# A change to a kernel

A Trainium2 kernel in Tile for eight cores. Each change is traced through the code before it is run; then its result is given, and at the end why.

## The inputs

From the reference program:

~~~python
kernel_name = 'mk_xattn_seq_d1_seqx_r2_51e4e8'
~~~

The reference program's inputs, by name, type and shape, before any split over the cores:

~~~text
x: bfloat16 [4, 2048, 640]
ctx_768: bfloat16 [4, 154, 384]
L0_xattn_Wq: bfloat16 [640, 640]
L0_xattn_Wk: bfloat16 [384, 640]
L0_xattn_Wv: bfloat16 [384, 640]
L0_xattn_Wq_ca: bfloat16 [4, 640]
L0_xattn_Wk_ca: bfloat16 [384, 640]
L0_xattn_Wv_ca: bfloat16 [384, 640]
L0_xattn_Wout: bfloat16 [640, 640]
L0_xattn_b_out: bfloat16 [640]
~~~

## The kernel

This version passes the check below.

~~~python
import ml_dtypes
import numpy as np
from concourse import mybir, bass
from concourse.libnrt import PhysicalAddress, get_dma_mask_from_physical, logical_to_physical_core_id
BATCH = ("core_a", "core_b")
F32 = mybir.dt.float32
BF = mybir.dt.bfloat16
ALU = mybir.AluOpType
AX = mybir.AxisListType
ACTF = mybir.ActivationFunctionType
H, NH, D, SK, CAD, S = 640, 8, 80, 150, 384, 2048
SC = float(1.0 / np.sqrt(80.0))
CQ = 193
PAIRS = [(j, h) for j in range(5) for h in range(NH) if max(128 * j, D * h) < min(128 * j + 128, D * h + D)]
JH = [[h for (jj, h) in PAIRS if jj == j] for j in range(5)]
JOFF = [PAIRS.index((j, JH[j][0])) for j in range(5)]
def input_shard_spec():
    return {"x": (BATCH, None, None), "ctx_768": (BATCH, None, None)}
def _consts():
    p = np.arange(128)
    m = np.zeros((128, 5, 8), np.float32)
    for j in range(5):
        for h in range(8):
            v = 128 * j + p - D * h
            m[:, j, h] = (v >= 0) & (v < D)
    mask2 = np.stack([((p // 4) % 8) == h for h in range(8)], 1).astype(np.float32)
    sel = np.zeros((128, 128), np.float32)
    for t in range(4):
        sel[t] = (p % 4) == t
    cb = np.concatenate([np.eye(128, dtype=np.float32), sel, m.reshape(128, 40), mask2], 1).astype(ml_dtypes.bfloat16)
    idx = np.linspace(0, CAD - 1, S).astype(np.int64)
    e = np.zeros((2, 98, 1024), np.float32)
    for half in range(2):
        for t in range(1024):
            w = t // 512
            c = idx[1024 * half + t] - 191 * half - 95 * w
            e[half, c, t] = 1.0
    return cb, e.astype(ml_dtypes.bfloat16)
def kernel(tc, ins, outs):
    nc = tc.nc
    out = outs[0]
    x, ctx = ins["x"], ins["ctx_768"]
    W = {k: ins["L0_xattn_" + k][:] if k == "b_out" else ins["L0_xattn_" + k][:, :] for k in ("Wq", "Wk", "Wv", "Wq_ca", "Wk_ca", "Wv_ca", "Wout", "b_out")}
    cb, e = _consts()
    id_d = nc.inline_tensor(np.eye(128, dtype=np.float32), name="const_i")
    cb_d = nc.inline_tensor(cb, name="const_b")
    e_d = nc.inline_tensor(e, name="const_e")
    pid = nc.sync.partition_id()
    half = nc.sync.snap(pid % 2)
    big = tc.sbuf_pool(name="big", bufs=1)
    work = tc.sbuf_pool(name="work", bufs=2)
    psA = tc.psum_pool(name="psA", bufs=2)
    psB = tc.psum_pool(name="psB", bufs=3)
    psU = tc.psum_pool(name="psU", bufs=1)
    with big as bp, work as wp, psA as pa, psB as pb, psU as pu:
        T = lambda shape, dt, name: bp.tile(shape, dt, name=name)
        NT = 8
        y = [T([128, H], BF, f"y{i}") for i in range(NT)]
        EN = mybir.EngineType
        early = tc.sbuf_pool(name="early", bufs=1)
        ep = early.__enter__()
        T2 = lambda shape, dt, name: ep.tile(shape, dt, name=name)
        ctx1 = T2([128, CAD], BF, "ctx1")
        ctx2 = T2([26, CAD], BF, "ctx2")
        can = T2([4, CAD], BF, "can")
        wqca = T2([4, H], BF, "wqca")
        cbt = T([128, cb.shape[1]], BF, "cbt")
        et = T([98, 1024], BF, "et")
        xT = T2([128, 5, S], BF, "xT")
        wq = T2([128, 5, H], BF, "wq")
        wqT = T2([128, 5, H], BF, "wqT")
        wk = T2([128, 3, H], BF, "wk")
        wv = T2([128, 3, H], BF, "wv")
        wkca = T2([128, 3, H], BF, "wkca")
        wvca = T2([128, 3, H], BF, "wvca")
        wo = T([128, 5, H], BF, "wo")
        xb = T([128, NT, H], BF, "xb")
        bb = T([128, H], BF, "bb")
        wz = T2([128, 512], BF, "wz")
        def wload(eng, t, w):
            eng.dma_start(out=t[:], in_=w.rearrange("(k p) f -> p k f", p=128))
        tok0 = [half * 1024, half * 1024 + 512, 1024 - half * 1024, 1536 - half * 1024]
        def xtload(g):
            nc.sync.dma_start_transpose(out=xT[:, :, 512 * g:512 * g + 512], in_=x[0, bass.ds(tok0[g], 512), :])
        manual = tc.manual_schedule(engines={EN.PE, EN.Activation, EN.DVE, EN.Pool, EN.SP})
        manual.__enter__()
        idf_t = T([128, 128], F32, "idf")
        idf = idf_t[:]
        nc.scalar.dma_start(out=cbt[:], in_=cb_d[:, :])
        nc.scalar.dma_start(out=wqca[:], in_=W["Wq_ca"])
        nc.scalar.dma_start(out=can[:], in_=ctx[0, 150:154, :])
        xtload(0)
        nc.scalar.dma_start(out=ctx1[:], in_=ctx[0, 0:128, :])
        nc.scalar.dma_start(out=ctx2[:], in_=ctx[0, 128:154, :])
        wload(nc.scalar, wq, W["Wq"])
        halfv = nc.vector.snap(nc.vector.partition_id() % 2)
        xtload(1)
        nc.sync.dma_start_transpose(out=wqT[:], in_=W["Wq"])
        xtload(2)
        xtload(3)
        nc.sync.dma_start(out=et[:], in_=e_d[bass.ds(half, 1), :, :].squeeze(0))
        nc.sync.dma_start(out=xb[:], in_=x[0, bass.ds(half * 1024, 1024), :].rearrange("(t p) f -> p t f", p=128))
        nc.sync.dma_start(out=idf, in_=id_d[:, :])
        nc.sync.dma_start(out=bb[:], in_=W["b_out"].partition_broadcast(128))
        wload(nc.sync, wo, W["Wout"])
        mask1 = cbt[:, 256:296].rearrange("p (j h) -> p j h", h=8)
        mask2 = cbt[:, 296:304]
        idb = cbt[:, 0:128]
        sel = cbt[0:4, 128:256]
        bank = lambda dt=F32, nm="pb": pb.tile([128, 512 if dt == F32 else 1024], dt, name="pb")
        nc.vector.memset(wz[:], 0.0)
        dummy = wp.tile([128, 1], F32, name="dummy")
        nc.scalar.activation(dummy[:], wz[:, 0:1], ACTF.Exp)
        encT = T2([128, 3, 288], BF, "encT")
        caT = T2([128, 3, 160], BF, "caT")
        xbt = T2([128, 16, 8, 32], BF, "xbt")
        vz = T([128, 10, 160], BF, "vz")
        pp = [T([128, 8, 160], BF, f"pp{i}") for i in range(2)]
        nc.gpsimd.memset(encT[:, :, 144:160], 0.0)
        nc.gpsimd.memset(caT[:], 0.0)
        nc.gpsimd.memset(xbt[:], 0.0)
        nc.gpsimd.memset(xbt[:, :, :, 24:25], 1.0)
        nc.gpsimd.memset(vz[:], 0.0)
        for t in pp:
            nc.gpsimd.memset(t[:, :, 150:160], 0.0)
        ps = bank()
        for i in range(8):
            nc.tensor.matmul(ps[:], wz[:, 0:128], wz[:], start=True, stop=True)
        ps = bank(BF)
        for j in range(5):
            nc.tensor.transpose(ps[:, 4 * j:4 * j + 4], wqca[:, 128 * j:128 * j + 128], idb[0:4, 0:4])
        wbd = T2([128, 5, 8, 4], BF, "wbd")
        nc.vector.tensor_tensor(
            wbd[:], ps[:, 0:20].rearrange("p (j t) -> p j t", t=4).unsqueeze(2).to_broadcast([128, 5, 8, 4]),
            mask1.unsqueeze(3).to_broadcast([128, 5, 8, 4]), ALU.mult)
        ps = bank()
        nc.tensor.matmul(ps[:, 0:CAD], sel, can[:], start=True, stop=True)
        psca = ps
        cabd = T2([128, 8, CQ], BF, "cabd")
        def cabuild(h0, h1):
            nc.vector.tensor_tensor(
                cabd[:, h0:h1], psca[:, bass.ds(halfv * 191, CQ)].unsqueeze(1).to_broadcast([128, h1 - h0, CQ]),
                mask2[:, h0:h1].unsqueeze(2).to_broadcast([128, h1 - h0, CQ]), ALU.mult)
        cabd2 = cabd[:].rearrange("p h c -> p (h c)")
        mu = T([128, 1], F32, "mu")
        kp = T([128, 4, 128], BF, "kp")
        qT = T([128, 5, 1024], BF, "qT")
        pca = {}
        def enctr():
            ps = bank(BF)
            ps3 = ps[:, 0:480].rearrange("p (k c) -> p k c", c=160)
            for k in range(3):
                nc.tensor.transpose(ps3[:, k, 0:128], ctx1[:, 128 * k:128 * k + 128], idb)
                nc.tensor.transpose(ps3[:, k, 128:154], ctx2[:, 128 * k:128 * k + 128], idb[0:26, 0:26])
            nc.vector.tensor_copy(encT[:, :, 0:150], ps3[:, :, 0:150])
            nc.vector.tensor_copy(caT[:, :, 150:154], ps3[:, :, 150:154])
            nc.vector.tensor_copy(encT[:, :, 160:288], encT[:, :, 0:128])
        def kprime(g):
            ps = bank()
            for k in range(5):
                for q in range(4):
                    nc.tensor.matmul(ps[32 * q:32 * q + 32, 0:128], wbd[:, k].rearrange("p h t -> p (h t)"),
                                     xT[:, k, 512 * g + 128 * q:512 * g + 128 * q + 128],
                                     start=(k == 0), stop=(k == 4), skip_group_check=True)
            if g == 0:
                for k in range(5):
                    for q in range(4):
                        nc.tensor.matmul(ps[32 * q:32 * q + 32, 128:129], wbd[:, k].rearrange("p h t -> p (h t)"),
                                         xT[:, k, 0:1], start=False, stop=(k == 4), skip_group_check=True)
                nc.vector.tensor_scalar(kp[:, g, :], ps[:, 0:128], ps[:, 128:129], SC, op0=ALU.subtract, op1=ALU.mult)
                nc.vector.tensor_copy(mu[:], ps[:, 128:129])
                return
            nc.vector.tensor_scalar(kp[:, g, :], ps[:, 0:128], mu[:], SC, op0=ALU.subtract, op1=ALU.mult)
        def quad(g, hp):
            if hp == 0:
                pca[g] = ep.tile([128, 4, 8 * CQ], BF, name="pca", bufs=3)
            t = pca[g]
            ss = [pa.tile([128, 2, 512], F32, name="s") for _ in range(2)]
            for q in range(4):
                nc.tensor.matmul(ss[q // 2][:, q % 2, 0:2 * CQ], kp[32 * q:32 * q + 32, g, :],
                                 cabd2[32 * q:32 * q + 32, 2 * CQ * hp:2 * CQ * hp + 2 * CQ], start=True, stop=True)
            for a in range(2):
                nc.scalar.activation(t[:, 2 * a:2 * a + 2, 2 * CQ * hp:2 * CQ * hp + 2 * CQ], ss[a][:, :, 0:2 * CQ], ACTF.Exp)
        def qproj(g, m, eng=None):
            ps = bank()
            for k in range(5):
                nc.tensor.matmul(ps[:], wq[:, k, 128 * m:128 * m + 128], xT[:, k, 512 * g:512 * g + 512],
                                 start=(k == 0), stop=(k == 4))
            if eng is None:
                nc.vector.tensor_copy(qT[:, m, 512 * g:512 * g + 512], ps[:])
            else:
                nc.scalar.copy(qT[:, m, 512 * g:512 * g + 512], ps[:])
        u = pu.tile([128, 512], F32, name="u")
        def xbproj(g):
            for a in range(2):
                ps = bank()
                p4 = ps[:].rearrange("p (t h x) -> p t h x", t=2, h=8)
                for t in range(2):
                    kt = 4 * g + 2 * a + t
                    for j in range(5):
                        n = len(JH[j])
                        nc.tensor.matmul(p4[:, t, JH[j][0]:JH[j][0] + n, 0:24], xT[:, j, 128 * kt:128 * kt + 128],
                                         bbk[:, JOFF[j]:JOFF[j] + n, :],
                                         start=(t == 0 and j == 0), stop=(j == 4), skip_group_check=True)
                nc.vector.tensor_copy(xbt[:, 4 * g + 2 * a:4 * g + 2 * a + 2, :, 0:24], p4[:, :, :, 0:24])
        def capv(g):
            for q in range(4):
                kt = 4 * g + q
                for h in range(8):
                    r = 32 * (h % 4)
                    nc.tensor.matmul(u[r:r + 32, CQ * (h // 4):CQ * (h // 4) + CQ], xbt[:, kt, h, :],
                                     pca[g][:, q, CQ * h:CQ * h + CQ],
                                     start=(kt == 0 and h < 4), stop=(kt == 15), skip_group_check=True)
        kb = T([128, 12, SK], BF, "kb")
        def kproj(j0, j1):
            ps = bank()
            for j in range(j0, j1):
                for k in range(3):
                    nc.tensor.matmul(ps[:, SK * (j - j0):SK * (j - j0) + SK], wk[:, k, 128 * j:128 * j + 128], encT[:, k, 0:SK],
                                     start=(j == j0 and k == 0), stop=(k == 2), skip_group_check=True)
            for j in range(j0, j1):
                n = len(JH[j])
                nc.vector.scalar_tensor_tensor(
                    kb[:, JOFF[j]:JOFF[j] + n, :], ps[:, SK * (j - j0):SK * (j - j0) + SK].unsqueeze(1).to_broadcast([128, n, SK]), SC,
                    mask1[:, j, JH[j][0]:JH[j][0] + n].unsqueeze(2).to_broadcast([128, n, SK]), op0=ALU.mult, op1=ALU.mult)
        k2 = T([128, 5, 4], F32, "k2")
        k2d = T([128, 5, 3], F32, "k2d")
        k2b = T([128, 5, 8, 3], BF, "k2b")
        bbk = T([128, 12, 24], BF, "bbk")
        def k2proj():
            ps = bank()
            pk = ps[:, 0:20].rearrange("p (j t) -> p j t", t=4)
            for j in range(5):
                for k in range(3):
                    nc.tensor.matmul(pk[:, j, :], wkca[:, k, 128 * j:128 * j + 128], caT[:, k, 150:154],
                                     start=(j == 0 and k == 0), stop=(k == 2), skip_group_check=True)
            nc.vector.tensor_scalar_mul(k2[:], pk, SC)
            nc.vector.tensor_tensor(k2d[:], k2[:, :, 0:3], k2[:, :, 3:4].to_broadcast([128, 5, 3]), ALU.subtract)
            nc.vector.tensor_tensor(k2b[:], k2d[:].unsqueeze(2).to_broadcast([128, 5, 8, 3]),
                                    mask1.unsqueeze(3).to_broadcast([128, 5, 8, 3]), ALU.mult)
        def bproj():
            ps = bank()
            pbm = ps[:, 0:120].rearrange("p (j x) -> p j x", x=24)
            for jo in range(5):
                for j in range(5):
                    nc.tensor.matmul(pbm[:, jo, :], wqT[:, j, 128 * jo:128 * jo + 128], k2b[:, j].rearrange("p h t -> p (h t)"),
                                     start=(jo == 0 and j == 0), stop=(j == 4), skip_group_check=True)
            for j in range(5):
                n = len(JH[j])
                nc.vector.tensor_tensor(
                    bbk[:, JOFF[j]:JOFF[j] + n, :], pbm[:, j, :].unsqueeze(1).to_broadcast([128, n, 24]),
                    mask1[:, j, JH[j][0]:JH[j][0] + n].unsqueeze(2).to_broadcast([128, n, 24]), ALU.mult)
        VC = [sorted({(128 * c) // 160, (128 * c + 127) // 160}) for c in range(10)]
        def vproj(cs, eng):
            ps = bank()
            off, cps = 0, []
            for c in cs:
                n = 80 * len(VC[c])
                st = (128 * c) % 160
                h0 = VC[c][0]
                for k in range(3):
                    nc.tensor.matmul(ps[:, off:off + n], encT[:, k, st:st + 128], wv[:, k, 80 * h0:80 * h0 + n],
                                     start=(c == cs[0] and k == 0), stop=(k == 2), skip_group_check=True)
                split = 160 - st if st else 128
                for i, h in enumerate(VC[c]):
                    lo, hi = (0, min(split, 128)) if i == 0 else (split, 128)
                    r = lo
                    while r < hi:
                        step = min(hi - r, {0: 128, 32: 32, 64: 64, 96: 32}[r])
                        cps.append((r, step, c, 80 * i, off + 80 * i))
                        r += step
                off += n
            for r, step, c, o, po in cps:
                if eng == "act":
                    nc.scalar.copy(vz[r:r + step, c, o:o + 80], ps[r:r + step, po:po + 80])
                else:
                    nc.vector.tensor_copy(vz[r:r + step, c, o:o + 80], ps[r:r + step, po:po + 80])
        v2 = T([128, 2, 4, 80], BF, "v2")
        def v2proj():
            for a in range(2):
                ps = bank()
                for k in range(3):
                    nc.tensor.matmul(ps[:, 0:320], caT[:, k, 26:154], wvca[:, k, 320 * a:320 * a + 320], start=(k == 0), stop=(k == 2))
                nc.vector.tensor_copy(v2[96:128, a].rearrange("p h d -> p (h d)"), ps[96:128, 0:320])
        def v2place():
            for h in range(4):
                c, r = divmod(160 * h + 150, 128)
                nc.sync.dma_start(out=vz[r:r + 4, c::5, 0:80], in_=v2[124:128, :, h, :])
        def warm(n):
            ps = bank()
            for i in range(n):
                nc.tensor.matmul(ps[:], wz[:, 0:128], wz[:], start=True, stop=True)
        p2e = T([128, NT, 8, 4], F32, "p2e")
        s4 = T([98, 2, 8, 4], F32, "s4")
        nc.vector.memset(s4[:], 0.0)
        def expand():
            ps = bank()
            for i in range(NT):
                nc.tensor.matmul(ps[:, 32 * i:32 * i + 32], et[:, 128 * i:128 * i + 128], p2[:, i // 4, :],
                                 start=(i == 0), stop=True, skip_group_check=True)
            nc.vector.tensor_copy(p2e[:].rearrange("p i h t -> p (i h t)"), ps[:, 0:256])
        st = {}
        def score(i, a):
            tk = slice(128 * i, 128 * i + 128)
            if a == 0:
                st[i] = dict(nm=wp.tile([128, 8], F32, name="nm"), l=wp.tile([128, 8], F32, name="l"), rl=wp.tile([128, 8], F32, name="rl"),
                             PT=wp.tile([128, 10, 128], BF, name="PT"), O=wp.tile([128, 8, 80], BF, name="O"), OT=wp.tile([128, 5, 128], BF, name="OT"))
            nm, l = st[i]["nm"], st[i]["l"]
            s = pa.tile([128, 2, 512], F32, name="s")
            for b in range(2):
                hp = 2 * a + b
                ops = []
                for j in range(5):
                    hs = [h for h in JH[j] if h // 2 == hp]
                    if hs:
                        ops.append((j, hs))
                ops.sort(key=lambda z: -len(z[1]))
                for n_, (j, hs) in enumerate(ops):
                    o = SK * (hs[0] - 2 * hp)
                    nc.tensor.matmul(s[:, b, o:o + SK * len(hs)], qT[:, j, tk],
                                     kb[:, PAIRS.index((j, hs[0])):PAIRS.index((j, hs[0])) + len(hs), :],
                                     start=(n_ == 0), stop=(n_ == len(ops) - 1), skip_group_check=True)
            nc.vector.tensor_reduce(nm[:, 4 * a:4 * a + 4], s[:, :, 0:300].rearrange("p b (h k) -> p b h k", k=SK), AX.X, ALU.max, negate=True)
            st[i][a] = s
        def expo(i, a):
            P, nm, l, s = pp[i % 2], st[i]["nm"], st[i]["l"], st[i][a]
            for k in range(4):
                h = 4 * a + k
                nc.scalar.activation(P[:, h, 0:SK], s[:, k // 2, SK * (k % 2):SK * (k % 2) + SK], ACTF.Exp,
                                     bias=nm[:, h:h + 1], accum_out=l[:, h:h + 1])
        def pca_(i, a):
            P, l = pp[i % 2], st[i]["l"]
            hs = slice(4 * a, 4 * a + 4)
            nc.gpsimd.tensor_tensor(P[:, hs, 150:154], p2e[:, i, hs, :], l[:, hs].unsqueeze(2).to_broadcast([128, 4, 4]), ALU.mult)
        def ptr(i, a):
            PT = st[i]["PT"]
            Pf = pp[i % 2][:].rearrange("p h k -> p (h k)")
            ps = bank(BF)
            for c in range(5):
                cc_ = 5 * a + c
                nc.tensor.transpose(ps[:, 128 * c:128 * c + 128], Pf[:, 128 * cc_:128 * cc_ + 128], idb)
            if a:
                nc.vector.tensor_copy(PT[:, 5:10, :].rearrange("p c t -> p (c t)"), ps[:, 0:640])
            else:
                nc.scalar.copy(PT[:, 0:5, :].rearrange("p c t -> p (c t)"), ps[:, 0:640])
        def pv(i, a):
            PT, O, rl, l = st[i]["PT"], st[i]["O"], st[i]["rl"], st[i]["l"]
            ps = bank()
            for c in range(5 * a, 5 * a + 5):
                n = 80 * len(VC[c])
                o = 80 * (VC[c][0] - 4 * a)
                nc.tensor.matmul(ps[:, o:o + n], PT[:, c, :], vz[:, c, 0:n], start=(c == 5 * a), stop=(c == 5 * a + 4), skip_group_check=True)
            if a == 0:
                nc.vector.reciprocal(rl[:], l[:])
            nc.vector.tensor_tensor(O[:, 4 * a:4 * a + 4, :], ps[:, 0:320].rearrange("p (h d) -> p h d", d=80),
                                    rl[:, 4 * a:4 * a + 4].unsqueeze(2).to_broadcast([128, 4, 80]), ALU.mult)
        def otr(i):
            O, OT = st[i]["O"], st[i]["OT"]
            Of = O[:].rearrange("p h d -> p (h d)")
            ps = bank(BF)
            for j in range(5):
                nc.tensor.transpose(ps[:, 128 * j:128 * j + 128], Of[:, 128 * j:128 * j + 128], idb)
            nc.vector.tensor_copy(OT[:].rearrange("p c t -> p (c t)"), ps[:, 0:640])
        def wout(i, a):
            OT = st[i]["OT"]
            ps = pu.tile([128, 512], F32, name="u") if a else bank()
            for j in range(5):
                nc.tensor.matmul(ps[:, 0:320], OT[:, j, :], wo[:, j, 320 * a:320 * a + 320], start=(j == 0), stop=(j == 4))
            nc.vector.tensor_tensor(y[i][:, 320 * a:320 * a + 320], ps[:, 0:320], xb[:, i, 320 * a:320 * a + 320], ALU.add)
        warm(1)
        cabuild(0, 2)
        kprime(0)
        warm(2)
        quad(0, 0)
        cabuild(2, 4)
        cabuild(4, 6)
        cabuild(6, 8)
        wload(nc.scalar, wkca, W["Wk_ca"])
        enctr()
        warm(2)
        quad(0, 1)
        wload(nc.scalar, wk, W["Wk"])
        qproj(0, 0)
        quad(0, 2)
        wload(nc.scalar, wvca, W["Wv_ca"])
        qproj(0, 1)
        quad(0, 3)
        wload(nc.scalar, wv, W["Wv"])
        kprime(1)
        qproj(0, 2)
        quad(1, 0)
        qproj(0, 3)
        quad(1, 1)
        k2proj()
        qproj(0, 4)
        quad(1, 2)
        bproj()
        qproj(1, 0)
        quad(1, 3)
        xbproj(0)
        kprime(2)
        qproj(1, 1)
        quad(2, 0)
        capv(0)
        kproj(0, 3)
        quad(2, 1)
        xbproj(1)
        v2proj()
        quad(2, 2)
        capv(1)
        kprime(3)
        kproj(3, 5)
        quad(2, 3)
        xbproj(2)
        vproj((3, 4), "dve")
        quad(3, 0)
        vproj((8, 9), "dve")
        capv(2)
        quad(3, 1)
        xbproj(3)
        vproj((0, 1, 2), "dve")
        quad(3, 2)
        nc.gpsimd.tensor_tensor(xb[:], xb[:], bb[:].unsqueeze(1).to_broadcast([128, NT, H]), ALU.add)
        qproj(1, 2)
        quad(3, 3)
        vproj((5, 6, 7), "act")
        v2place()
        score(0, 0)
        capv(3)
        us = [T2([128, CQ], F32, f"us{a}") for a in range(2)]
        rl2 = T([98, 2, 8], F32, "rl2")
        prod = T2([98, 2, 8, 24], F32, "prod")
        m2 = T([98, 2, 8], F32, "m2")
        e4 = T([98, 2, 8, 4], F32, "e4")
        l2 = T([98, 2, 8], F32, "l2")
        p2 = T([98, 2, 32], BF, "p2")
        nc.vector.tensor_copy(us[0][:], u[:, 0:CQ])
        nc.scalar.copy(us[1][:], u[:, CQ:2 * CQ])
        expo(0, 0)
        score(0, 1)
        tp = pb.tile([128, 512], F32, name="pb")
        for a in range(2):
            for w in range(2):
                nc.tensor.transpose(tp[0:98, 256 * w + 128 * a:256 * w + 128 * a + 128], us[a][:, 95 * w:95 * w + 98], idf)
        tv = tp[0:98, :].rearrange("p (w h x) -> p w h x", w=2, h=8)
        nc.vector.reciprocal(rl2[:], tv[:, :, :, 24])
        nc.vector.tensor_tensor(prod[:], tv[:, :, :, 0:24], rl2[:].unsqueeze(3).to_broadcast([98, 2, 8, 24]), ALU.mult)
        nc.vector.tensor_reduce(s4[:, :, :, 0:3], prod[:].rearrange("p w h (y t) -> p w y t h", t=3), AX.X, ALU.add)
        nc.vector.tensor_reduce(m2[:], s4[:], AX.X, ALU.max)
        nc.vector.tensor_tensor(e4[:], s4[:], m2[:].unsqueeze(3).to_broadcast([98, 2, 8, 4]), ALU.subtract)
        expo(0, 1)
        nc.scalar.activation(e4[:], e4[:], ACTF.Exp)
        qproj(1, 3, "act")
        score(1, 0)
        qproj(1, 4, "act")
        expo(1, 0)
        nc.vector.tensor_reduce(l2[:], e4[:], AX.X, ALU.add)
        nc.vector.reciprocal(l2[:], l2[:])
        nc.vector.tensor_tensor(p2[:].rearrange("p w (h t) -> p w h t", t=4), e4[:], l2[:].unsqueeze(3).to_broadcast([98, 2, 8, 4]), ALU.mult)
        expand()
        pca_(0, 0)
        pca_(0, 1)
        early.__exit__(None, None, None)
        late = tc.sbuf_pool(name="late", bufs=1)
        lp = late.__enter__()
        evA = [lp.tile([128, 3, H], BF, name=f"evA{i}") for i in range(NT)]
        evB = [lp.tile([128, 4, H], BF, name=f"evB{i}") for i in range(NT)]
        ov = out.rearrange("b (h t p) f -> p t (b h) f", h=2, p=128)
        with tc.collective(replica_groups=[list(range(8))], shared_outs=[t[:] for t in evA + evB], sems=2 * NT) as cc:
            def send(i, c0, c1, sA, sB):
                for arm in tc.SwitchCoreId([EN.Pool], n=512):
                    rank = arm.logical % 8
                    tgt = logical_to_physical_core_id(arm.logical - rank, arm.node_id_4, trn_type="TRN2")
                    pa_ = PhysicalAddress.from_phys(tgt)
                    if rank == 0:
                        if i == 0:
                            cc.wait_entry_barrier(synchronizes=[t[:] for t in evA + evB])
                        cc.wait_inc(sA, 3 * 16, acquire=[evA[i][:, :, c0:c1]])
                        cc.wait_inc(sB, 4 * 8, acquire=[evB[i][:, :, c0:c1]])
                    else:
                        dst = evA[i][:, rank - 1, c0:c1] if rank < 4 else evB[i][:, rank - 4, c0:c1]
                        cc.remote_dma(dst, y[i][:, c0:c1], remote_sem=sA if rank < 4 else sB, pid=pa_.pnc, routing_id=pa_.rid,
                                      dma_engine_mask=get_dma_mask_from_physical(arm.pa.phys, tgt))
                nc.sync.dma_start(out=ov[:, i, 0, c0:c1], in_=y[i][:, c0:c1], cond=(pid == 0))
                nc.sync.dma_start(out=ov[:, i, 1:4, c0:c1], in_=evA[i][:, :, c0:c1], cond=(pid == 0))
                nc.sync.dma_start(out=ov[:, i, 4:8, c0:c1], in_=evB[i][:, :, c0:c1], cond=(pid == 0))
            for i in range(NT + 1):
                n, m = i + 1 < NT, i >= 1
                if n and i:
                    score(i + 1, 0)
                if i < NT:
                    ptr(i, 0)
                if n:
                    if i:
                        expo(i + 1, 0)
                    pca_(i + 1, 0)
                if i < NT:
                    ptr(i, 1)
                if m:
                    otr(i - 1)
                if n:
                    score(i + 1, 1)
                    expo(i + 1, 1)
                    pca_(i + 1, 1)
                if i < NT:
                    pv(i, 0)
                    pv(i, 1)
                if m:
                    wout(i - 1, 0)
                    wout(i - 1, 1)
                    send(i - 1, 0, 640, cc.sems[2 * i - 2], cc.sems[2 * i - 1])
        manual.__exit__(None, None, None)
        late.__exit__(None, None, None)
~~~

## The check

Each version is built for the chip and then run in the instruction-level simulator with its race detector on. The run must end, and the outputs must be finite and agree with the reference within bounds. A version can fail by a data race, a semaphore race, a deadlock, NaN or inf, wrong values, a read of memory that it has not written, or a refusal by the build. The simulator fills memory that was never written with NaN and refuses most reads of bytes that still belong to an earlier tile. Tile gives a tile its slot at its first write; tiles of one tag take their slots in the order in which the code first writes them, while other ready work may be reordered; a deadlock over slots is found when the kernel is built.

## Change 1, to the kernel above

~~~diff
--- before.py
+++ after.py
@@ -42,7 +42,8 @@
     x, ctx = ins["x"], ins["ctx_768"]
     W = {k: ins["L0_xattn_" + k][:] if k == "b_out" else ins["L0_xattn_" + k][:, :] for k in ("Wq", "Wk", "Wv", "Wq_ca", "Wk_ca", "Wv_ca", "Wout", "b_out")}
     cb, e = _consts()
-    id_d = nc.inline_tensor(np.eye(128, dtype=np.float32), name="const_i")
+    grp = np.repeat(np.eye(32, dtype=np.float32), 4, axis=0)
+    id_d = nc.inline_tensor(np.concatenate([np.eye(128, dtype=np.float32), grp], 1), name="const_i")
     cb_d = nc.inline_tensor(cb, name="const_b")
     e_d = nc.inline_tensor(e, name="const_e")
     pid = nc.sync.partition_id()
@@ -84,8 +85,8 @@
             nc.sync.dma_start_transpose(out=xT[:, :, 512 * g:512 * g + 512], in_=x[0, bass.ds(tok0[g], 512), :])
         manual = tc.manual_schedule(engines={EN.PE, EN.Activation, EN.DVE, EN.Pool, EN.SP})
         manual.__enter__()
-        idf_t = T([128, 128], F32, "idf")
-        idf = idf_t[:]
+        idf_t = T([128, 160], F32, "idf")
+        idf = idf_t[:, 0:128]
         nc.scalar.dma_start(out=cbt[:], in_=cb_d[:, :])
         nc.scalar.dma_start(out=wqca[:], in_=W["Wq_ca"])
         nc.scalar.dma_start(out=can[:], in_=ctx[0, 150:154, :])
@@ -100,7 +101,7 @@
         xtload(3)
         nc.sync.dma_start(out=et[:], in_=e_d[bass.ds(half, 1), :, :].squeeze(0))
         nc.sync.dma_start(out=xb[:], in_=x[0, bass.ds(half * 1024, 1024), :].rearrange("(t p) f -> p t f", p=128))
-        nc.sync.dma_start(out=idf, in_=id_d[:, :])
+        nc.sync.dma_start(out=idf_t[:], in_=id_d[:, :])
         nc.sync.dma_start(out=bb[:], in_=W["b_out"].partition_broadcast(128))
         wload(nc.sync, wo, W["Wout"])
         mask1 = cbt[:, 256:296].rearrange("p (j h) -> p j h", h=8)
@@ -367,6 +368,53 @@
             for j in range(5):
                 nc.tensor.matmul(ps[:, 0:320], OT[:, j, :], wo[:, j, 320 * a:320 * a + 320], start=(j == 0), stop=(j == 4))
             nc.vector.tensor_tensor(y[i][:, 320 * a:320 * a + 320], ps[:, 0:320], xb[:, i, 320 * a:320 * a + 320], ALU.add)
+        LIMIT = 60.0
+        camax = T2([128, 1], F32, "camax")
+        kmax = T2([128, 1], F32, "kmax")
+        okf = T2([1, 2], F32, "okf")
+        oki = T2([1, 1], mybir.dt.int32, "oki")
+        def guard():
+            nc.vector.tensor_reduce(kmax[:], kp[:].rearrange("p g k -> p (g k)"), AX.X, ALU.max, apply_absolute_value=True)
+            nc.vector.tensor_tensor(kmax[:], kmax[:], camax[:], ALU.mult)
+            ps = bank()
+            nc.tensor.matmul(ps[0:1, 0:32], kmax[:], idf_t[:, 128:160], start=True, stop=True)
+            nc.vector.tensor_reduce(okf[:, 0:1], ps[0:1, 0:32], AX.X, ALU.max)
+            nc.vector.tensor_scalar(oki[:], okf[:, 0:1], LIMIT, None, op0=ALU.is_le)
+        mx4 = T2([98, 4], F32, "mx4")
+        mx1 = T2([98, 1], F32, "mx1")
+        nmB = T2([98, 2, 128], BF, "nmB")
+        pex = T2([128, CQ], BF, "pex")
+        cah = T2([128, CQ], BF, "cah")
+        kpg = T2([128, 128], BF, "kpg")
+        xbh = T2([128, 4, 32], BF, "xbh")
+        def exact(tp):
+            tph = tp[0:98, :].rearrange("p (w h x) -> p w h x", w=2, h=8)
+            with tc.For_i(0, 8) as h:
+                nc.vector.tensor_copy(cah[:], cabd[:, bass.ds(h, 1), :].squeeze(1))
+                for w in range(2):
+                    for q in range(4):
+                        ps = bank()
+                        nc.tensor.matmul(ps[0:98, :], cah[32 * q:32 * q + 32, 95 * w:95 * w + 98],
+                                         kp[32 * q:32 * q + 32].rearrange("p g k -> p (g k)"), start=True, stop=True)
+                        nc.vector.tensor_reduce(mx4[:, q:q + 1], ps[0:98, :], AX.X, ALU.max)
+                    nc.vector.tensor_reduce(mx1[:], mx4[:], AX.X, ALU.max, negate=True)
+                    nc.vector.tensor_copy(nmB[:, w, :], mx1[:].to_broadcast([98, 128]))
+                acc = bank()
+                nc.tensor.matmul(acc[0:98, 0:64], wz[:, 0:98], wz[:, 0:64], start=True, stop=False, skip_group_check=True)
+                with tc.For_i(0, 4) as g:
+                    nc.vector.tensor_copy(kpg[:], kp[:, bass.ds(g, 1), :].squeeze(1))
+                    nc.vector.tensor_copy(xbh[:], xbt[:, bass.ds(g * 4, 4), bass.ds(h, 1), :].squeeze(2))
+                    for q in range(4):
+                        ps = bank()
+                        nc.tensor.matmul(ps[:, 0:CQ], kpg[32 * q:32 * q + 32, :], cah[32 * q:32 * q + 32, :],
+                                         start=True, stop=False, skip_group_check=True)
+                        nc.tensor.matmul(ps[:, 0:98], nmB[:, 0, :], idb[0:98, 0:98], start=False, stop=False, skip_group_check=True)
+                        nc.tensor.matmul(ps[:, 98:CQ], nmB[:, 1, :], idb[0:98, 3:98], start=False, stop=True, skip_group_check=True)
+                        nc.scalar.activation(pex[:], ps[:, 0:CQ], ACTF.Exp)
+                        for w in range(2):
+                            nc.tensor.matmul(acc[0:98, 32 * w:32 * w + 32], pex[:, 95 * w:95 * w + 98], xbh[:, q, :],
+                                             start=False, stop=False, skip_group_check=True)
+                nc.vector.tensor_copy(tph[:, :, bass.ds(h, 1), :].squeeze(2), acc[0:98, 0:64].rearrange("p (w x) -> p w x", w=2))
         warm(1)
         cabuild(0, 2)
         kprime(0)
@@ -375,6 +423,7 @@
         cabuild(2, 4)
         cabuild(4, 6)
         cabuild(6, 8)
+        nc.vector.tensor_reduce(camax[:], psca[:, 0:CAD], AX.X, ALU.max, apply_absolute_value=True)
         wload(nc.scalar, wkca, W["Wk_ca"])
         enctr()
         warm(2)
@@ -412,6 +461,7 @@
         kproj(3, 5)
         quad(2, 3)
         xbproj(2)
+        guard()
         vproj((3, 4), "dve")
         quad(3, 0)
         vproj((8, 9), "dve")
@@ -422,11 +472,13 @@
         quad(3, 2)
         nc.gpsimd.tensor_tensor(xb[:], xb[:], bb[:].unsqueeze(1).to_broadcast([128, NT, H]), ALU.add)
         qproj(1, 2)
+        ok = nc.values_load(oki[:], engines=[EN.PE, EN.Activation, EN.DVE], skip_runtime_bounds_check_because="0/1 flag, only compared")
         quad(3, 3)
         vproj((5, 6, 7), "act")
         v2place()
         score(0, 0)
         capv(3)
+        expo(0, 0)
         us = [T2([128, CQ], F32, f"us{a}") for a in range(2)]
         rl2 = T([98, 2, 8], F32, "rl2")
         prod = T2([98, 2, 8, 24], F32, "prod")
@@ -435,13 +487,16 @@
         l2 = T([98, 2, 8], F32, "l2")
         p2 = T([98, 2, 32], BF, "p2")
         nc.vector.tensor_copy(us[0][:], u[:, 0:CQ])
-        nc.scalar.copy(us[1][:], u[:, CQ:2 * CQ])
-        expo(0, 0)
+        nc.vector.tensor_copy(us[1][:], u[:, CQ:2 * CQ])
         score(0, 1)
         tp = pb.tile([128, 512], F32, name="pb")
         for a in range(2):
             for w in range(2):
                 nc.tensor.transpose(tp[0:98, 256 * w + 128 * a:256 * w + 128 * a + 128], us[a][:, 95 * w:95 * w + 98], idf)
+        with tc.If(ok >= 1, preferred_fallthrough_block=False) as safe:
+            pass
+        with safe.Else():
+            exact(tp)
         tv = tp[0:98, :].rearrange("p (w h x) -> p w h x", w=2, h=8)
         nc.vector.reciprocal(rl2[:], tv[:, :, :, 24])
         nc.vector.tensor_tensor(prod[:], tv[:, :, :, 0:24], rl2[:].unsqueeze(3).to_broadcast([98, 2, 8, 24]), ALU.mult)
~~~

### Trace

1. The hunks in order.
 - Constant `const_i` grows from [128,128] to [128,160]; `grp` is eye(32) repeated 4 times on rows.
 - `idf_t` becomes [128,160] F32; `idf` is the view `idf_t[:, 0:128]`, and the load now fills `idf_t[:]`.
 - New tiles in `early`: `camax`, `kmax`, `okf`, `oki`, `mx4`, `mx1`, `nmB`, `pex`, `cah`, `kpg`, `xbh`. New functions `guard` (one "pb" bank) and `exact` ("pb" banks, two dynamic loops).
 - A reduce of `psca` to `camax` after `cabuild(6, 8)`.
 - `guard()` after `xbproj(2)`.
 - `values_load(oki)` on PE, Activation and DVE before `quad(3,3)`.
 - `expo(0, 0)` moves ahead of the `us` copies; the `us[1]` copy moves from ACT to DVE.
 - An If/Else after the four transposes into `tp`; Else runs `exact(tp)`.

2. Constant and load. `np.concatenate([eye, grp], 1)` is 128×160, and `dma_start(out=idf_t[:], in_=id_d[:, :])` is 128×160 on both sides. Each F32 transpose still takes `idf` of 128×128. Columns 128:160 are written by the same DMA before `guard` reads them, and that read is tracked on the tile. Space grows by 128 bytes a partition here and by about 1.8 KB in `early`. A rough sum is 59 KB for `big`, 10 KB for `work` and 110 KB for `early`, well under the roughly 208 KiB usable that the Trainium skill's SBUF page gives.

3. `camax`. `nc.vector.tensor_reduce(camax[:], psca[:, 0:CAD], ...)` reads columns 0..383, all written by `matmul(ps[:, 0:CAD], sel, can[:])`. Does this late reader block the three "pb" slots? The tiles are: warm-up, transposes, `psca`, `warm(1)`, `kprime(0)`, then `warm(2)`. The release of `psca` already sat behind `cabuild(6, 8)` on DVE; the new reduce is the next DVE instruction and needs nothing from the PE beyond `psca`. The DVE work ahead of it is `kprime(0)`, whose matmuls precede `warm(2)` on the PE. No cycle forms, at most a longer wait.

4. `guard` data. `kp` is [128,4,128], and slices g=0..3 come from `kprime(0..3)`; `kprime(3)` stands before `kproj(3, 5)`, earlier than `guard()`. So every byte of `kp` is written. The partition index is 32q+4h+t. Row p of `psca` is `can[p % 4]`, since `sel[t] = (p % 4) == t`. Multiplying the two maxima and summing groups of four partitions gives one bound per (q,h), which is what `grp` with 32 columns does. The matmul has lhsT [128,1] and rhs [128,32], both F32, output [1,32] at partition 0, within one bank. The reduce reads `ps[0:1, 0:32]` only, and `okf[:, 0:1]` is written before its read; `okf` column 1 is never read. `oki` is int32, holding 0 or 1, in SBUF.

5. `guard` order. DVE does two ops, PE one matmul, DVE two more. The PE matmul waits for DVE's `kmax`, and DVE's prior items are the copies of `xbproj(2)`, whose matmuls are earlier on the PE. The bank of `guard` follows those two among three slots, and every earlier holder that is read is read by DVE before `kmax`. Closed.

6. `values_load`. It stands after `qproj(1, 2)`, while `oki` is written on DVE in `guard`, so all three engines wait on an earlier DVE item. Nothing on DVE between them depends on PE work after the load. `quad(3,3)` merely starts later. Closed by the position of `guard()`.

7. `expo(0, 0)` before the copies. It reads `st[0][0]` and `nm`, both produced by `score(0, 0)`, which stands before `capv(3)`. It writes `pp[0]` columns 0:150, and Pool's earlier memset covers columns 150:160, so the two do not meet. ACT's earlier items are `quad(3,3)` and the `vproj((5, 6, 7), "act")` copies. No ACT item waits on something later.
 `nc.vector.tensor_copy(us[1][:], u[:, CQ:2 * CQ])` reads columns 193..385 of the `u` bank, written by `capv` with h//4 = 1. F32 into F32 SBUF is legal on DVE. Moving it removes an ACT/DVE pair on one bank. `us[1]` is next read by PE transposes as before.

8. PSUM budget in `exact`. Pool sizes are 2×2 + 3 + 1 = 8 banks. `tp` holds one "pb" slot across the branch, since `tv` reads it later. In the first phase `ps` cycles through the other two. Then `acc` takes one, leaving one for the inner `ps`, each released after its Exp. The two score tiles are in "psA" and untouched. Is a fourth live "pb" tile present? Prior banks were consumed by the `vproj` and `qproj` copies; none is held. The count is exactly three, without a cycle: PE writes `ps`, ACT reads it, PE uses `pex`.

9. `exact` values, trip h=0. `cah` is [128,193]; slice `95*w:95*w+98` gives 0:98 and 95:193, inside. `mx4[:, q]` covers q=0..3, then `mx1` is the negated max. `nmB[:, 0, :]` times `idb[0:98, 0:98]` adds nm to columns 0..97; `idb[0:98, 3:98]` has 95 columns and fills 98..192, where column c takes window row c−95. A middle trip h=3, g=2 reads `xbt` tiles 8..11; the last, h=7, g=3, reads 12..15 of 16. `acc` is opened by a zero matmul over columns 0:64, then 2×32 columns accumulate. The copy back has [98,2,32] on both sides. The first matmul clears the bank's bits and the later ones accumulate.

10. Row tiles in `exact`. `kpg[32 * q:...]` uses 32 rows and the next matmul 98 rows, into one bank. The PSUM page of the Trainium skill warns that different row tiles of one tiling mode can collide there; whether this 32-row/98-row mix collides it does not say. This matters only if Else executes.

11. Which branch runs? The passing code takes Exp without max subtraction and stays finite. The bound is a sum of four products of a scaled, centred `kp` maximum and a context maximum. The input scale is not printed; moderate inputs give a bound under 60, and then `ok` is 1 and the empty arm is taken, leaving `tp` as the transposes wrote it. With a larger bound, step 9 shows the fallback computes the same ratio, as the subtraction cancels in `rl2`.

12. Control flow. If spans the three engines holding `ok`; the body issues only on PE, ACT and DVE, which matches. The loops' back edges use an all-engine barrier by default, whereas Pool and SP carry no `ok`. Would a barrier inside the arm miss them? The lines that decide which engines join a loop nested in a branch are not printed, so this stays open as a residual risk, and a runtime matter only if Else is taken; a build check could also object.

13. Early tiles. Those of `exact` are first written inside Else and belong to `early`, which closes after `pca_(0, 1)`. Nothing reads them outside Else. The `late` tiles reuse that space behind the tracked releases.

14. Weighing. No certain fault appears: bounds, banks, operands and order all close. The riskiest new access is the `tv` read of `tp` after the branch; the transposes into `tp` precede If, which closes it on the taken arm. The main remaining risk is a build or loop rule for nested loops in a three-engine branch. The expectation is a pass.

Verdict before the run: it passes the check (chance of passing: 68 in 100).

### Result

The version deadlocked.

~~~text
concourse.bass_interp.DeadlockException: Deadlock detected!
Tile pb_1013 (needed by I-999, BassTileLoopBlock from kernel.py::404) is waiting for a slot of tag 'pb' (without tag= or offset=, a tile's tag is its name) of pool 'psB' (bufs=3); only 2 of that tag's slots are held (by pb_950, pb_997), but this control-flow block can't start until as many are free as its body uses.
If the tiles on a line above must be live at the same time, raise bufs= for their tag or give some of them another tag.
Core 0, ins I-1041, InstTensorCopy from kernel.py::417 deadlocked waiting for instruction I-1039, InstMatmult from kernel.py::415 to complete in instruction I-1041
Core 0, ins I-1041, InstTensorCopy from kernel.py::417 deadlocked waiting for instruction I-1040, InstMatmult from kernel.py::415 to complete in instruction I-1041
Core 0, ins I-1041, InstTensorCopy from kernel.py::417 deadlocked waiting for instruction I-999, BassTileLoopBlock from kernel.py::404 to start in instruction I-1041
Core 0, ins I-6467, BassTileRelease from test.py::544 deadlocked waiting for instruction I-1022, InstMatmult from kernel.py::411 to complete in instruction I-6467
Core 0, ins I-6467, BassTileRelease from test.py::544 deadlocked waiting for instruction I-1015, InstMatmult from kernel.py::411 to complete in instruction I-6467
Core 0, ins I-6467, BassTileRelease from test.py::544 deadlocked waiting for instruction I-1030, InstMatmult from kernel.py::412 to complete in instruction I-6467
Core 0, ins I-6467, BassTileRelease from test.py::544 deadlocked waiting for instruction I-1023, InstMatmult from kernel.py::412 to complete in instruction I-6467
Core 0, ins I-6467, BassTileRelease from kernels/test_tile_
~~~

## Trying a fix

The message, cut at its end, says the inner loop of `exact` (I-999, line 404) cannot start: pb_1013 needs a slot of tag 'pb', bufs=3, with two held by pb_950 and pb_997. Counting allocations, pb_950 is `tp`, read after the branch, and pb_997 is `acc`, read by the copy I-1041 after the loop. One slot is free, but `ps = bank()` under `for q in range(4)` makes four tiles in that body, and a control-flow block waits for its slots before it starts; likely it asks for more than one. Neither holder can leave first. The repair makes the loop need no new slot. One scratch bank, first written before both loops and rewritten in place, leaves `tp`, scratch and `acc`: three. The first phase allocates in a loop too and is changed likewise.

~~~diff
--- before.py
+++ after.py
@@ -390,9 +390,10 @@
         def exact(tp):
             tph = tp[0:98, :].rearrange("p (w h x) -> p w h x", w=2, h=8)
+            ps = bank()
+            nc.tensor.matmul(ps[:], wz[:, 0:128], wz[:], start=True, stop=True)
             with tc.For_i(0, 8) as h:
                 nc.vector.tensor_copy(cah[:], cabd[:, bass.ds(h, 1), :].squeeze(1))
                 for w in range(2):
                     for q in range(4):
-                        ps = bank()
                         nc.tensor.matmul(ps[0:98, :], cah[32 * q:32 * q + 32, 95 * w:95 * w + 98],
                                          kp[32 * q:32 * q + 32].rearrange("p g k -> p (g k)"), start=True, stop=True)
@@ -406,5 +407,4 @@
                     nc.vector.tensor_copy(xbh[:], xbt[:, bass.ds(g * 4, 4), bass.ds(h, 1), :].squeeze(2))
                     for q in range(4):
-                        ps = bank()
                         nc.tensor.matmul(ps[:, 0:CQ], kpg[32 * q:32 * q + 32, :], cah[32 * q:32 * q + 32, :],
                                          start=True, stop=False, skip_group_check=True)
~~~

The inner loop now needs no slot, and the outer loop needs one for `acc` while `tp` and the scratch bank hold the other two. Each rewrite of the scratch waits for the reduce or Exp that read it, so values stay the same. The count is exactly three, without a spare. Remaining risks are a hidden fault in loops nested in a three-engine branch, or in the moved items; these weigh more than the slot count. Chance of passing: 72 in 100.

The patched version was refused by the build.

~~~text
ValueError: tc.If if_I-955: instruction I-17925 in arm block tile_context_88_test_kernel_if_I-955_false executes on engine Pool, but the condition value is only available on Activation, DVE, PE — engines without the condition value skip the If's arms entirely, so this work would never execute and anything synchronizing with it would deadlock at the join. Make the condition value available on Pool (e.g. values_load(..., engines=...) or alloc_registers(..., engines=...) that include it), or move this work out of the If.
~~~

### A second try, on top of the first

The slot fault is gone: the message names no 'pb' tile now, and a fault that it hid shows. The If if_I-955 has instruction I-17925 on Pool in its false arm, while the condition is held only by Activation, DVE and PE. `exact` issues no Pool work of its own; its two `tc.For_i` loops have back edges that drain and synchronise all engines, so I-17925 likely belongs to a loop. The line at fault is `values_load(oki[:], engines=[EN.PE, EN.Activation, EN.DVE], ...)`, a risk that step 12 left open. A repair has to let every engine of that barrier decide the branch, so Pool and SP are both added. Unrolling the loops would also do, at the price of several hundred instructions in the arm.

~~~diff
--- before.py
+++ after.py
@@ -473,5 +473,5 @@
         nc.gpsimd.tensor_tensor(xb[:], xb[:], bb[:].unsqueeze(1).to_broadcast([128, NT, H]), ALU.add)
         qproj(1, 2)
-        ok = nc.values_load(oki[:], engines=[EN.PE, EN.Activation, EN.DVE], skip_runtime_bounds_check_because="0/1 flag, only compared")
+        ok = nc.values_load(oki[:], engines=[EN.PE, EN.Activation, EN.DVE, EN.Pool, EN.SP], skip_runtime_bounds_check_because="0/1 flag, only compared")
         quad(3, 3)
         vproj((5, 6, 7), "act")
~~~

With the value on all five engines, each enters or skips the arm and joins the loop barriers. Pool and SP wait at the load for `oki`, whose DVE and PE work stands earlier and needs nothing they issue later, so no cycle forms. Their later items, `v2place` and `pca_`, keep their order around the branch. The remaining risk is a build rule or a hidden fault in the nested loops, or a register limit. Chance of passing: 73 in 100.

The patched version passed the check.

The run bears out both repairs together for the check; the patched version was not run on a chip. The patch cures the slot wait and the Pool refusal. In the fallback, all trips of `q` now rewrite one bank. Nothing printed shows which arm of the If the run took, so the pass does not by itself show that `exact` gives right values. SP was added without a message naming it, and no run tested it alone. "several hundred instructions" is false: the unrolled body is 127 per head, 1016 in all.

## Why change 1 failed

A control-flow block waits until as many slots of a tag are free as its body uses beyond those that its tiles already hold; the first message states the wait. Before the change no loop or branch used `pb` tiles, so each bank only had to be free at its own first write. The second message gives the other rule: an engine without the condition value skips the arms of an If, so any engine with work in an arm, Pool here, must hold it.

On a chip. The build stops while the instructions are being ordered, so no program exists and nothing reaches a chip.

The trace in hindsight. Step 8 went wrong. It counted the held tiles correctly, then concluded "The count is exactly three, without a cycle". It assumed that a loop body needs free slots one at a time, as straight-line code does. No step asked what must be free before the loop block starts.

Step 12 came close to the second fault. It wrote that the body's engines match those holding `ok`, which was false because the arm also held Pool work, yet it doubted whether a barrier inside the arm would miss Pool and SP, and it said that a build check could object. The build did object, for Pool. The step weighed this mainly as a matter for when Else is taken.

The slot order and the engines of an arm are both settled during the build, so the value of `ok` and the bound of 60 in step 11 could avert neither fault. Step 14 named the `tv` read as the riskiest access, although `tp` mattered for the slot it held through the loop. Its statement that "bounds, banks, operands and order all close" was false for the banks and the order. Its last risk, "a build or loop rule for nested loops in a three-engine branch", fits the second refusal; the first was about slots.

To carry over. When a change adds a loop or branch under Tile, subtract the tiles of each tag that stay live across the block from `bufs` and compare the remainder with the new tiles of the whole body, since the block may wait for more than one slot at its start; a body that reuses one slot in turn may still count as more. Then check that every engine with work in a branch's arm, a nested loop's own included, holds the condition value.
